# A change to a kernel

A Trainium2 kernel in raw Bass. Each change is traced through the code before it is run; then its result is given, and at the end why.

## The inputs

From the reference program:

~~~python
kernel_name = 'mk_xattn_seq_d4_seqx_r8_c029d6'
~~~

The reference program's inputs, by name, type and shape:

~~~text
x: float32 [2, 512, 128]
ctx_512: float32 [2, 32, 64]
mask_BxSxS_ik0: int32 [2, 512, 512]
mask_Bx1xS2_if1: int32 [2, 1, 32]
L0_xattn_Wq: float32 [128, 128]
L0_xattn_bq: float32 [128]
L0_xattn_Wk: float32 [64, 128]
L0_xattn_bk: float32 [128]
L0_xattn_Wv: float32 [64, 128]
L0_xattn_bv: float32 [128]
L0_xattn_Wo: float32 [128, 128]
L0_xattn_bo: float32 [128]
L1_xattn_norm_g: float32 [128]
L1_xattn_norm_b: float32 [128]
L1_xattn_sa_kv: float32 [6, 128, 2048]
L1_xattn_sa_q: float32 [6, 128, 1024]
L1_xattn_sa_ow: float32 [6, 1024, 128]
L1_xattn_sa_ob: float32 [6, 128]
L1_xattn_ca_kv: float32 [6, 64, 2048]
L1_xattn_ca_q: float32 [6, 128, 1024]
L1_xattn_ca_ow: float32 [6, 1024, 128]
L1_xattn_ca_ob: float32 [6, 128]
L1_xattn_ff_w1: float32 [6, 128, 512]
L1_xattn_ff_b1: float32 [6, 512]
L1_xattn_ff_w2: float32 [6, 512, 128]
L1_xattn_ff_b2: float32 [6, 128]
L1_xattn_pre_g: float32 [6, 128]
L1_xattn_pre_b: float32 [6, 128]
L2_xattn_Wq: float32 [128, 128]
L2_xattn_bq: float32 [128]
L2_xattn_Wk: float32 [64, 128]
L2_xattn_bk: float32 [128]
L2_xattn_Wv: float32 [64, 128]
L2_xattn_bv: float32 [128]
L2_xattn_gamma: float32 [128]
L2_xattn_beta: float32 [128]
L3_xattn_norm_g: float32 [128]
L3_xattn_norm_b: float32 [128]
L3_xattn_sa_kv: float32 [6, 128, 2048]
L3_xattn_sa_q: float32 [6, 128, 1024]
L3_xattn_sa_ow: float32 [6, 1024, 128]
L3_xattn_sa_ob: float32 [6, 128]
L3_xattn_ca_kv: float32 [6, 64, 2048]
L3_xattn_ca_q: float32 [6, 128, 1024]
L3_xattn_ca_ow: float32 [6, 1024, 128]
L3_xattn_ca_ob: float32 [6, 128]
L3_xattn_ff_w1: float32 [6, 128, 512]
L3_xattn_ff_b1: float32 [6, 512]
L3_xattn_ff_w2: float32 [6, 512, 128]
L3_xattn_ff_b2: float32 [6, 128]
L3_xattn_pre_g: float32 [6, 128]
L3_xattn_pre_b: float32 [6, 128]
~~~

## The kernel

This version passes the check below. Parts that the changes do not touch are left out, as marked.

~~~python
from contextlib import ExitStack
import concourse.bass as bass
from concourse import mybir
F32 = mybir.dt.float32
F32R = mybir.dt.float32r
I32 = mybir.dt.int32
ALU = mybir.AluOpType
ACT = mybir.ActivationFunctionType
AX = mybir.AxisListType
B = 2
S = 512
D = 128
SK = 32
DK = 64
H = 16
HD = 64
NP = H // 2
FF = 512
NL = 6
QT = S // 128
# ... lines 21 to 28 left out
FREE = 1
# ... lines 30 to 40 left out
FOLD = {"K": (23, 0), "U": (23, 2), "M0": (24, 1), "M1": (26, 2), "N0": (27, 2), "N1": (30, 2)}
FIRST = (False, True, False, True)
MIDDLE = (True, True, True, True)
LAST = (True, True, True, False)
DRAIN = (True, False, True, False)
def slots(kind, b):
    carry, own, rest, more = kind
    at = {}
    def put(where, name):
        assert where not in at
        at[where] = name
    for p in range(NP):
# ... lines 53 to 63 stand in the diff
        for name, where in REST.items():
            if name != "T0" or more:
                put(where, name)
        if b == 0 and more:
            for name, where in FOLD.items():
                put(where, name)
    return at
# ... lines 71 to 77 stand in the diff
        self.g = layer + k * NL
        self.b, self.kind = b, kind
        self.slots = slots(kind, b)
        self.order = fills(kind, b)
        first, odd, even = (len(fills(*x)) for x in ((FIRST, 0), (MIDDLE, 1), (MIDDLE, 0)))
        last, drain = len(fills(LAST, 1)), len(fills(DRAIN, 0))
        stack = len(ENTRY) + first + (NL - 1) * (odd + even) + last + drain
        base = k * stack + len(ENTRY)
        if kind == FIRST:
            self.base = base
        elif kind == MIDDLE:
            self.base = base + first + trip * (odd + even) + (odd if b == 0 else 0)
        else:
            self.base = base + first + (NL - 1) * (odd + even) + (last if kind == DRAIN else 0)
        self.entry = k * stack
        self.rb = 1 - b
        self.rg = self.g if b else self.g - 1
        rests = trip * 2 + (1 if b == 0 else 0) if kind == MIDDLE else 2 * (NL - 1) + (kind == DRAIN)
        self.norm = k * (2 + 6 * NL) + 2 + rests * 3 - (kind == DRAIN)
        self.step = (self.g * 2 + b) * STEPS
# ... lines 98 to 116 stand in the diff
        def sb(name, shape, dt=F32):
            return st.enter_context(nc.sbuf_tensor(name, shape, dt))
        def sem(name):
            return st.enter_context(nc.semaphore(name))
        t = sb("t", [128, NT, D])
        cap = sb("cap", [128, NT, S])
# ... lines 123 to 128 left out
        rows_sb = sb("rows_sb", [128, 2 * NL * 3, D])
        stats = sb("stats", [128, NT, 6])
        mv = sb("mv", [128, NT, 2])
        vpe = sb("vpe", [128, NT])
        rstd = sb("rstd", [128, NT])
        xhat = sb("xhat", [128, NT, D])
# ... lines 135 to 147 stand in the diff
        E = sb("E", [128, 2, 2, S])
        rsum = sb("rsum", [128, 2, 2, QT])
        rinv = sb("rinv", [128, 2, 2, QT])
        rx = sb("rx", [128, QT, 2, HD])
        PT = sb("PT", [128, 2, 2, KT, 128])
        Rsb = sb("Rsb", [128, S])
        OT = sb("OT", [128, S])
        ckv_sb = sb("ckv_sb", [DK, 2, NP, 128])
        cqo_sb = sb("cqo_sb", [128, 2, NP, D])
        KBD = sb("KBD", [128, NP, B, 2, SK])
        VBD = sb("VBD", [128, NP, B, 2, SK])
        Mw = sb("Mw", [128, B, H * SK])
# ... lines 160 to 164 left out
        PX = sb("PX", [128, 2, 4, 128])
# ... lines 166 to 191 left out
        SC = [st.enter_context(nc.psum_tensor(f"SC{h}", [128, S], F32)) for h in range(2)]
        TR = [st.enter_context(nc.psum_tensor(f"TR{h}", [128, 4, 128], F32)) for h in range(2)]
        O = st.enter_context(nc.psum_tensor("O", [128, S], F32))
        X = st.enter_context(nc.psum_tensor("X", [128, S], F32))
        ACC = [st.enter_context(nc.psum_tensor(f"ACC{b}", [128, QT, D], F32)) for b in range(B)]
# ... lines 197 to 209 left out
        ln_mv = sem("ln_mv")
        ln_vpe = sem("ln_vpe")
        ln_rstd = sem("ln_rstd")
# ... lines 213 to 227 stand in the diff
        turned = [sem(f"turned{h}") for h in range(2)]
        pt_ready = [sem(f"pt_ready{h}") for h in range(2)]
        pv_done = sem("pv_done")
# ... lines 231 to 242 left out
        dve_passed = sem("dve_passed")
# ... lines 244 to 246 left out
        def each_half(eng, k, half):
            half(Count(k, 0, 0, FIRST))
            with eng.Fori(0, NL - 1) as l:
                half(Count(k, l, 1, MIDDLE, l))
                half(Count(k, l + 1, 0, MIDDLE, l))
            half(Count(k, NL - 1, 1, LAST))
            half(Count(k, NL, 0, DRAIN))
        def flat(ap):
# ... lines 255 to 274 stand in the diff
                sp.dma_start(cqo_sb[:, :, :, :], cqo[bass.ds(g, 1), :, :, :, :]
                             .rearrange("o p a n d -> (o p) a n d")).then_inc(ld_c, 16)
            def ff_weights(g):
                sp.wait_ge(ff_out, FREE + g * 2)
                sp.dma_start(ffw_sb[:, :, :], ffw[bass.ds(g, 1), :, :, :]
                             .rearrange("o p a n -> (o p) a n")).then_inc(ld_ff, 16)
                sp.dma_start(cols_sb[:, :], cols[bass.ds(g, 1), :, :]
                             .rearrange("o p n -> (o p) n")).then_inc(ld_ff, 16)
            sp.dma_start(t[:, :, :], x.rearrange("b (q p) d -> p (b q) d", p=128)).then_inc(ld_in, 16)
            sp.dma_start(ctx_sb[:, :], ctx.rearrange("b m d -> (b m) d")).then_inc(ld_in, 16)
            sp.dma_start(w0_sb[:, :, :], w0).then_inc(ld_w0, 16)
            sp.dma_start(w0kv_sb[:, :, :], w0kv).then_inc(ld_w0, 16)
            sp.dma_start(cols0_sb[:, :], cols0).then_inc(ld_w0, 16)
            sp.dma_start(rows0_sb[:, :, :], rows0.partition_broadcast(128)).then_inc(ld_w0, 16)
            sp.dma_start(norm_sb[:, :, :], norms).then_inc(ld_w0, 16)
            sp.dma_start(cm_sb[:, :, :],
                         cmask.rearrange("b o m -> (b o) m").partition_broadcast(128)).then_inc(ld_mask, 16)
            sp.dma_start(cap[:, :, :].bitcast(I32), mask.rearrange("b (q p) k -> p (b q) k", p=128)).then_inc(ld_mask, 16)
            for k in range(2):
                g0 = k * NL
                if k:
                    sp.wait_ge(pv_done, g0 * 2 * STEPS)
                    sp.dma_start(w2_sb[:, :, :], w2).then_inc(ld_w2, 16)
                    sp.dma_start(w2kv_sb[:, :, :], w2kv).then_inc(ld_w2, 16)
# ... lines 299 to 305 stand in the diff
                if k == 0:
                    sp.dma_start(rows_sb[:, :, :], rows.rearrange("g a n -> (g a) n")
                                 .partition_broadcast(128)).then_inc(ld_rows, 16)
                with sp.Fori(0, NL - 1) as l:
# ... lines 310 to 316 stand in the diff
                        pair_weights((g + 1) * NP + p, p)
                ff_weights(g0 + NL - 1)
            for b in range(B):
                sp.wait_ge(res_ready[b], 2 + 6 * NL)
                sp.dma_start(out[b:b + 1, :, :].rearrange("b (q p) d -> p (b q) d", p=128),
                             tiles(t, b)).then_inc(stored, 16)
            sp.wait_ge(stored, 32)
        @block.gpsimd
        def _(pool):
            pool.memset(ident[:, :], 0.0).then_inc(const_ready, 1)
            pool.wait_ge(const_ready, 1)
            pool.affine_select(out=ident[:, :], in_=ident[:, :], compare_op=ALU.not_equal, fill=1.0,
# ... lines 329 to 333 left out
            def norm_factor(e, b, eps):
                pool.wait_ge(ln_mv, e + 1)
                pool.sem_inc(pool_passed, 1)
                pool.tensor_scalar(vpe[:, QT * b:QT * b + QT], tiles(mv, b)[:, :, 1:2].rearrange("p j o -> p (j o)"),
                                   eps, None, ALU.add).then_inc(ln_vpe, 1)
# ... lines 339 to 352 stand in the diff
                                   ALU.subtract).then_inc(tn_low[b], 1)
            def add_bias(e, b, row):
                pool.wait_ge(ln_xhat, e + 1)
                pool.sem_inc(pool_passed, 1)
                pool.tensor_tensor(tiles(t, b), tiles(t, b),
                                   rows_sb[:, bass.ds(row, 1), :].to_broadcast([128, QT, D]),
                                   ALU.add).then_inc(bias_added[b], 1)
            def half(c):
                rest = c.kind[2]
                for s in range(STEPS):
                    p, q = divmod(s, QT)
                    if q == 0 and before(c, p):
                        pool.wait_ge(rinv_ready, c.pair + p)
                        pool.sem_inc(pool_passed, 1)
                        pool.tensor_copy(rx[:, :, :, :], rinv[:, (p - 1) % 2, :, :].rearrange("p h q -> p q h")
                                         .unsqueeze(3).to_broadcast([128, QT, 2, HD])).then_inc(rx_ready, 1)
                    if rest:
# ... lines 370 to 379 stand in the diff
                    norm_factor(c.norm, rb, EPS)
                if s == NORM1:
                    add_bias(c.norm, rb, rg * 3 + 1)
                for j in range(QT):
                    if s == CROSS[j] + CROSS_SUM:
                        pool.wait_ge(x_inv, (rg * 2 + rb) * QT + j + 1)
                        pool.tensor_tensor(XB[:, j, :, :], XB[:, j, :, :],
                                           xinv[:, j, :].unsqueeze(2).to_broadcast([128, H, SK]),
                                           ALU.mult).then_inc(x_norm, 1)
                for j in range(QT):
                    if s == CROSS[j]:
                        pool.wait_ge(x_max, (rg * 2 + rb) * QT + j + 1)
                        pool.tensor_tensor(XB[:, j, :, :], XB[:, j, :, :],
                                           xmax[:, j, :].unsqueeze(2).to_broadcast([128, H, SK]),
                                           ALU.subtract).then_inc(x_sub, 1)
# ... lines 395 to 400 left out
                if s == NORM0 and more:
                    add_bias(c.norm + 2, rb, rg * 3 + 3)
                if s == SPLIT0 and more:
                    low_tn(rb, rg + 1)
            pool.wait_ge(ld_rows, 16)
            for k in range(2):
                if k:
                    pool.wait_ge(ff_out, FREE + 2 * NL)
                    pool.memset(v2[:, :, :], 0.0).then_inc(bd_zero, 1)
                    for b in range(B):
                        norm_factor(6 * NL + b, b, EPS2)
                for b in range(B):
# ... lines 413 to 423 stand in the diff
        def _(dve):
            n1 = 0
            def stage1(ins):
# ... lines 427 to 429 left out
            def read_T(dst):
                for b in range(B):
                    stage1(dve.tensor_copy(dst[:, b, :], flat(TR[b][:, :, :])))
            def queries_keys_values(cols_, v_stage):
                for b in range(B):
                    stage1(dve.tensor_scalar(q0T[:, b, :], SC[b][:, :], cols_[:, 0:1], None, ALU.add))
# ... lines 436 to 470 left out
            for b in range(B):
                dve.tensor_tensor(tiles(t, b), ACC[b][:, :, :], tiles(t, b), ALU.add).then_inc(res_ready[b], 1)
# ... lines 473 to 475 left out
            def statistics(e, b, res):
# ... lines 477 to 481 left out
                dve.sem_inc(dve_passed, 1)
# ... lines 483 to 485 left out
            def norm_tiles(e, b):
                dve.wait_ge(ln_rstd, e + 1)
                for j in range(QT * b, QT * b + QT):
                    ins = dve.tensor_scalar(xhat[:, j, :], t[:, j, :], mv[:, j, 0:1], rstd[:, j:j + 1],
                                            ALU.subtract, ALU.mult)
                ins.then_inc(ln_xhat, 1)
# ... lines 492 to 503 stand in the diff
                for s in range(STEPS):
                    p, q = divmod(s, QT)
                    n = c.step + s
                    for h in range(2 * own):
                        dve.wait_ge(scored[h], n + 1)
                        if carry or s >= 2:
                            dve.wait_ge(expd[h], n - 1)
                        dve.sem_inc(dve_passed, 1)
                        dve.tensor_tensor_reduce(Ms[:, s % 2, h, :], SC[h][:, :], cap[:, b * QT + q, :], -SCALE,
                                                 3.0e38, ALU.add, ALU.min,
                                                 nmax[:, s % 2, h:h + 1]).then_inc(capped[h], 1)
                    slot(c, s, 0)
# ... lines 516 to 521 left out
                    if q == 1 and before(c, p):
                        dve.wait_ge(pv_done, n - 1)
                        dve.wait_ge(fill_read, FREE + c.fill(f"R{p - 1}") + 1)
                        dve.tensor_tensor(OT[:, :], O[:, :], Rsb[:, :], ALU.mult).then_inc(ot_ready, 1)
# ... lines 526 to 530 left out
                    slot(c, s, 2)
                    if rest:
                        rest_of_layer(c, s)
            def slot(c, s, i):
# ... lines 535 to 544 stand in the diff
                    dve.tensor_tensor(XB[:, j, :, :], X[:, :].rearrange("p (h m) -> p h m", h=H),
                                      ccap[:, rb:rb + 1, :].to_broadcast([128, H, SK]),
                                      ALU.add).then_inc(fill_read, 1)
                    dve.wait_ge(fill_read, FREE + f + 1)
                    dve.tensor_reduce(xmax[:, j, :], XB[:, j, :, :], AX.X, ALU.max).then_inc(x_max, 1)
                if name[0] == "F" and int(name[1]) % 2:
                    m = int(name[1])
                    dve.wait_ge(fill, f + 1)
                    dve.tensor_scalar(hT[:, m, :], X[:, :], cols_sb[:, 2 + m:3 + m], 0.0,
                                      ALU.add, ALU.max).then_inc(fill_read, 1)
            def rest_of_layer(c, s):
                rb, rg, k, more = c.rb, c.rg, c.k, c.kind[3]
# ... lines 557 to 563 left out
                for j in range(QT):
                    if s == CROSS[j] + CROSS_SUM:
                        dve.wait_ge(x_exp, tile + j + 1)
                        dve.tensor_reduce(xsum[:, j, :], XB[:, j, :, :], AX.X, ALU.add).then_inc(x_sum, 1)
# ... lines 568 to 575 left out
                if s == FF_DONE:
                    dve.wait_ge(ff_out, FREE + rg * 2 + rb + 1)
# ... lines 578 to 582 left out
            for k in range(2):
                g0 = k * NL
                if k:
# ... lines 586 to 606 left out
                    for b in range(B):
                        statistics(6 * NL + b, b, 1 + 3 * NL)
                        norm_tiles(6 * NL + b, b)
                    dve.wait_ge(ln_xhat, 6 * NL + 2)
                    stage1(dve.tensor_tensor(xhat[:, :, :], xhat[:, :, :],
                                             rows2_sb[:, 1:2, :].to_broadcast([128, NT, D]), ALU.mult))
                    dve.wait_ge(dve1, base + 14)
                    for b in range(B):
                        dve.tensor_tensor(tiles(t, b), tiles(xhat, b), rows2_sb[:, 2:3, :].to_broadcast([128, QT, D]),
                                          ALU.add).then_inc(res_ready[b], 1)
                e = k * (2 + 6 * NL)
                for b in range(B):
# ... lines 619 to 640 stand in the diff
                               bias=bias).then_inc(fill_read, 1)
            def normed_high(b, f, k):
                normed(b, f, norm_sb[:, k, 0:1], norm_sb[:, k, 1:2])
                act.wait_ge(fill_read, FREE + f + 1)
                act.activation(tnh[:, b, :], tnT[:, b, :], ACT.Copy).then_inc(tn_high[b], 1)
            def fold_out(name, f):
                act.wait_ge(fill, f + 1)
                if name in "KU":
                    for h in range(2):
                        bd = KBD if name == "K" else VBD
                        ins = act.activation(bd[HD * h:HD * h + HD, :, :, h, :], X[HD * h:HD * h + HD, :]
                                             .rearrange("p (n b m) -> p n b m", n=NP, b=B), ACT.Copy)
# ... lines 653 to 658 left out
                ins.then_inc(fill_read, 1)
            def half(c):
                carry, own, rest, more = c.kind
                for s in range(STEPS):
                    p, q = divmod(s, QT)
                    n = c.step + s
                    def exponentials(h):
                        act.wait_ge(capped[h], FREE + n + 1)
# ... lines 667 to 671 left out
                    slot(c, s, 0)
                    if own:
                        exponentials(0)
                    slot(c, s, 1)
# ... lines 676 to 681 stand in the diff
                        act.wait_ge(turned[0], n)
                        if carry or s >= 3:
                            act.wait_ge(pv_done, n - 2)
# ... lines 685 to 696 stand in the diff
                f = c.fill(name) if name != " " else None
# ... lines 698 to 703 stand in the diff
                if name == "T1":
                    normed(rb, f, norm_sb[:, k, 0:1], norm_sb[:, k, 1:2])
                if name == "T2":
# ... lines 707 to 710 left out
                if name[0] == "P":
                    j = int(name[1])
                    act.wait_ge(fill, f + 1)
                    if j >= 2:
                        act.wait_ge(x_out, (rg * 2 + rb) * QT + j - 1)
                    act.activation(flat(PX[:, j % 2, :, :]), X[:, :], ACT.Copy).then_inc(fill_read, 1)
                if name[0] == "F" and int(name[1]) % 2 == 0:
                    m = int(name[1])
                    act.wait_ge(fill, f + 1)
                    act.activation(hT[:, m, :], X[:, :], ACT.Relu,
                                   bias=cols_sb[:, 2 + m:3 + m]).then_inc(fill_read, 1)
# ... lines 722 to 728 left out
            for k in range(2):
                if k:
                    act.wait_ge(dve1, 18 + 9)
                    act.activation(p2[:, :], X[0:B * SK, :], ACT.Exp, scale=SCALE1, bias=m2[:, 0:1],
                                   accum_out=z2[:, 0:1]).then_inc(act1, 1)
# ... lines 734 to 746 stand in the diff
                        fold_out(name, at + f)
                each_half(act, k, half)
        @block.tensor
        def _(pe):
            for free in (*capped, *pt_ready, fill_read):
                pe.sem_inc(free, FREE)
            def three(out_, wh, wl, mh, ml):
                pe.matmul(out_, wh, ml, start=True, stop=False)
                pe.matmul(out_, wl, mh, start=False, stop=False)
                return pe.matmul(out_, wh, mh, start=False, stop=True)
            def turn_tokens(src):
# ... lines 758 to 774 left out
            for j in range(NT):
                b, q = divmod(j, QT)
                mm = pe.matmul(X[:, j * SK:j * SK + SK], q0T[:, b, q * 128:q * 128 + 128],
                               k0T[:, b * SK:b * SK + SK], start=True, stop=True)
            mm.then_inc(pe1, 1)
            pe.wait_ge(dve1, 13)
            for j in range(NT):
                b, q = divmod(j, QT)
                mm = pe.transpose(TR[b][0:B * SK, q, :], p0[:, j, :], ident[:, :])
            mm.then_inc(pe1, 1)
            pe.wait_ge(dve1, 15)
            for b in range(B):
                mm = pe.matmul(SC[b][:, :], v0[:, :], p0T[:, b, :], start=True, stop=True)
            mm.then_inc(pe1, 1)
            pe.wait_ge(dve1, 17)
            for j in range(NT):
                b, q = divmod(j, QT)
                mm = pe.matmul(ACC[b][:, q, :], a0T[:, b, q * 128:q * 128 + 128], w0_sb[:, 1, :],
                               start=True, stop=True)
            mm.then_inc(pe1, 1)
            def turn_normed(f, e, b):
                pe.wait_ge(fill_read, FREE + f)
                pe.wait_ge(ln_xhat, e + 1)
# ... lines 798 to 814 stand in the diff
                if name == "K":
                    pe.wait_ge(ld_c, (g + 1) * 32)
                if name in "KU":
                    for n in range(NP):
                        mm = pe.matmul(X[:, n * 64:n * 64 + 64], ckv_sb[:, "KU".index(name), n, :], ctxT[:, :],
                                       start=True, stop=True)
                elif name[0] == "M":
                    for m in range(4):
                        n = int(name[1]) * 4 + m
                        mm = pe.matmul(X[:, m * 128:m * 128 + 128], cqo_sb[:, 0, n, :],
                                       KBD[:, n, :, :, :].rearrange("p b h m -> p (b h m)"), start=True, stop=True)
                else:
                    for n in range(NP):
                        mm = pe.matmul(X[64 * (n % 2):64 * (n % 2) + 64, (n // 2) * D:(n // 2) * D + D],
                                       VBD[:, n, int(name[1]), :, :].rearrange("p h m -> p (h m)"),
                                       cqo_sb[:, 1, n, :], start=True, stop=True)
                mm.then_inc(fill, 1)
            def half(c):
                carry, own, rest, more = c.kind
                g, b = c.g, c.b
                for s in range(STEPS):
                    p, q = divmod(s, QT)
# ... lines 837 to 855 stand in the diff
                        times_v(c, s)
                    if rest:
                        rest_of_layer(c, s)
                    slot(c, s, 1)
                    if (s > 0 and own) or (s == 0 and carry):
                        for h in range(2):
                            pe.wait_ge(expd[h], n)
                            pe.wait_ge(pt_ready[h], FREE + n - 1)
                            for m in range(KT):
                                mm = pe.transpose(TR[h][:, m, :], E[:, (s - 1) % 2, h, m * 128:m * 128 + 128],
                                                  ident[:, :])
                            mm.then_inc(turned[h], 1)
                    slot(c, s, 2)
            def slot(c, s, i):
                name = c.slots.get((s, i), " ")
                if name == " ":
                    return
                f = c.fill(name)
# ... lines 874 to 894 stand in the diff
                    for m in range(QT):
                        mm = pe.transpose(X[:, m * 128:m * 128 + 128],
                                          rx[:, m, :, :].rearrange("p h d -> p (h d)"), ident[:, :])
                    mm.then_inc(fill, 1)
                if name[0] == "T":
                    turn_normed(f, c.norm + {"T1": 0, "T2": 1, "T0": 2}[name], rb)
                if name[0] == "S":
                    j = int(name[1])
                    pe.wait_ge(fill_read, FREE + f)
                    pe.matmul(X[:, :], tnT[:, rb, j * 128:j * 128 + 128], Mw[:, rb, :], start=True,
                              stop=True).then_inc(fill, 1)
                if name[0] == "P":
                    j = int(name[1])
                    pe.wait_ge(x_norm, (rg * 2 + rb) * QT + j + 1)
                    pe.wait_ge(fill_read, FREE + f)
                    xb = XB[:, j, :, :].rearrange("p h m -> p (h m)")
                    for m in range(4):
                        mm = pe.transpose(X[:, m * 128:m * 128 + 128], xb[:, m * 128:m * 128 + 128], ident[:, :])
                    mm.then_inc(fill, 1)
                if name[0] == "F":
# ... lines 915 to 917 left out
                    pe.wait_ge(fill_read, FREE + f)
                    pe.matmul(X[:, :], ffw_sb[:, 0, m * 128:m * 128 + 128], tnT[:, rb, :], start=True,
                              stop=True).then_inc(fill, 1)
                if name in FOLD:
                    fold_context(name, f, g)
            def times_v(c, s):
                n = c.step + s - 2
                p, q = divmod(s - 2, QT)
                if q == 0 and (p > 0 or c.kind[0]):
                    pe.wait_ge(ot_ready, c.pair + p)
                for h in range(2):
                    pe.wait_ge(pt_ready[h], FREE + n + 1)
                for m in range(KT):
                    for h in range(2):
                        mm = pe.matmul(O[HD * h:HD * h + HD, q * 128:q * 128 + 128],
                                       V[:, p % 2, m, HD * h:HD * h + HD], PT[:, s % 2, h, m, :],
                                       start=(m == 0), stop=(m == KT - 1))
                mm.then_inc(pv_done, 1)
            def rest_of_layer(c, s):
                rb, rg = c.rb, c.rg
                for j in range(QT):
                    if s == CROSS_OUT[j]:
                        pe.wait_ge(fill_read, FREE + c.fill(f"P{j}") + 1)
                        for m in range(4):
                            mm = pe.matmul(ACC[rb][:, j, :], PX[:, j % 2, m, :], Nw[:, rb, m, :],
                                           start=(m == 0), stop=(m == 3))
                        mm.then_inc(x_out, 1)
                if s == FF_OUT:
                    pe.wait_ge(fill_read, FREE + c.fill(f"F{NF - 1}") + 1)
                if 0 <= s - FF_OUT < 2:
                    for q in range(2 * (s - FF_OUT), 2 * (s - FF_OUT) + 2):
                        for m in range(NF):
                            mm = pe.matmul(ACC[rb][:, q, :], hT[:, m, q * 128:q * 128 + 128],
                                           ffw_sb[:, 1, m * 128:m * 128 + 128], start=(m == 0), stop=(m == NF - 1))
                    if s == FF_OUT + 1:
                        mm.then_inc(ff_out, 1)
            for k in range(2):
                if k:
                    d1 = 18
                    for b in range(B):
                        pe.wait_ge(res_ready[b], 1 + 3 * NL)
# ... lines 959 to 963 left out
                    for b in range(B):
                        mm = pe.matmul(X[SK * b:SK * b + SK, :], k0T[:, SK * b:SK * b + SK], q0T[:, b, :],
                                       start=True, stop=True)
                    mm.then_inc(pe1, 1)
                    pe.wait_ge(dve1, d1 + 11)
                    for j in range(NT):
                        b, q = divmod(j, QT)
                        mm = pe.matmul(ACC[b][:, q, :], p2[:, q * 128:q * 128 + 128], v2[:, b, :],
                                       start=True, stop=True)
                    mm.then_inc(pe1, 1)
# ... lines 974 to 988 stand in the diff
def kernel(**inputs):
    import numpy as np
    import concourse.bacc as bacc
    from concourse.bass_utils import run_bass_kernel_spmd
    a = {k: np.asarray(v) for k, v in inputs.items()}
    stacks = ("L1_xattn_", "L3_xattn_")
# ... lines 995 to 1004 stand in the diff
    arrays = {
        "x": a["x"], "ctx": a["ctx_512"], "mask": a["mask_BxSxS_ik0"], "cmask": a["mask_Bx1xS2_if1"],
        "w0": np.stack([a["L0_xattn_Wq"], a["L0_xattn_Wo"]], 1),
        "w0kv": np.stack([a["L0_xattn_Wk"], a["L0_xattn_Wv"]], 1),
        "w2": a["L2_xattn_Wq"][:, None, :],
        "w2kv": np.stack([a["L2_xattn_Wk"], a["L2_xattn_Wv"]], 1),
        "rows0": np.stack([a["L0_xattn_bv"], a["L0_xattn_bo"]]),
# ... lines 1012 to 1018 stand in the diff
        "cols": np.concatenate([both("pre_g")[:, :, None], both("pre_b")[:, :, None],
                                both("ff_b1").reshape(G, NF, 128).transpose(0, 2, 1)], 2),
        "rows": np.stack([both("sa_ob"), both("ca_ob"), both("ff_b2")], 1),
        "norms": np.stack([np.stack([a[s + "norm_g"], a[s + "norm_b"]], 1) for s in stacks], 1),
    }
    arrays = {k: np.ascontiguousarray(v) for k, v in arrays.items()}
    nc = bacc.Bacc("TRN2", target_bir_lowering=False, num_devices=1)
    aps = {k: nc.dram_tensor(k, v.shape, mybir.dt.from_np(v.dtype), kind="ExternalInput").ap()
           for k, v in arrays.items()}
    out = nc.dram_tensor("out", (B, S, D), F32, kind="ExternalOutput").ap()
    build(nc, out=out, **aps)
    r = run_bass_kernel_spmd(nc, [arrays], core_ids=[0])
    return r.results[0]["out"]
~~~

## The check

Each version is built for the chip and then run in the instruction-level simulator with its race detector on. The run must end, and the outputs must be finite and agree with the reference within bounds. A version can fail by a data race, a semaphore race, a deadlock, NaN or inf, wrong values, a read of memory that it has not written, or a refusal by the build. The simulator fills memory that was never written with NaN and refuses most reads of bytes that still belong to an earlier tile.

## Change 1, to the kernel above

~~~diff
--- before.py
+++ after.py
@@ -53,11 +53,12 @@
         s = p * QT
         if own:
             put((s, 0), f"V{p}")
-            if p < NP - 1 if b == 0 else p == NP - 1 and more:
-                put((s, 2), f"A{p + 1}")
-            if p < NP - 1 or more:
-                put((s + 1, 2), f"H{p + 1}0")
-                put((s + 2, 0), f"H{p + 1}1")
+            if p < NP - 1:
+                for i, (q, slot) in enumerate(((0, 2), (1, 1), (1, 2), (2, 0))):
+                    put((s + q, slot), f"Y{p + 1}{i}")
+            elif more:
+                for i, (q, slot) in enumerate(((1, 1), (1, 2), (2, 0), (3, 0))):
+                    put((s + q, slot), f"Y{p + 1}{i}")
         if (p > 0 or carry) and (own or p == 0):
             put((s + 1, 0), f"R{p - 1}")
     if rest:
@@ -71,7 +72,7 @@
 def fills(kind, b):
     at = slots(kind, b)
     return [at[where] for where in sorted(at)]
-ENTRY = ["A0", "T00", "H00", "H01", "T01", *FOLD]
+ENTRY = ["T00", "Y00", "Y01", "Y02", "Y03", "T01", *FOLD]
 class Count:
     def __init__(self, k, layer, b, kind, trip=0):
         self.k, self.layer = k, layer
@@ -98,19 +99,9 @@
         self.pair = (self.g * 2 + b) * NP
     def fill(self, name):
         return self.base + self.order.index(name)
-    def split(self, name=None):
-        splits = [x for x in self.order if x[0] in "AH"]
-        odd, even = (sum(x[0] in "AH" for x in fills(MIDDLE, b)) for b in (1, 0))
-        last = sum(x[0] in "AH" for x in fills(LAST, 1))
-        stack = 3 + even + (NL - 1) * (odd + even) + last
-        before = self.k * stack + 3 + self.layer * (odd + even) + self.b * even
-        assert stack % 2 == 0 and (odd + even) % 2 == 0
-        return before + (splits.index(name) if name else 0)
-    def buffer(self, name):
-        splits = [x for x in self.order if x[0] in "AH"]
-        even = sum(x[0] in "AH" for x in fills(MIDDLE, 0))
-        return (3 + self.b * even + splits.index(name)) % 2
-def build(nc, x, ctx, mask, cmask, w0, w0kv, w2, w2kv, rows0, rows2, cols0, cols2, wqk, wvo, ckv, cqo, ffw, cols, rows,
+    def keys(self, p, h):
+        return (self.pair + p) * 2 + h
+def build(nc, x, ctx, mask, cmask, w0, w0kv, w2, w2kv, rows0, rows2, cols0, cols2, wqkvo, ckv, cqo, ffw, cols, rows,
           norms, out):
     st = ExitStack()
     with st:
@@ -135,13 +126,13 @@
         tnT = sb("tnT", [128, B, S])
         tnh = sb("tnh", [128, B, S], F32R)
         tnl = sb("tnl", [128, B, S], F32R)
-        wqk_sb = sb("wqk_sb", [HD, NP, 2, 2, D])
-        wvo_sb = sb("wvo_sb", [128, NP, 2, 128])
-        Ah = sb("Ah", [128, NP, 2, D], F32R)
-        Al = sb("Al", [128, NP, 2, D], F32R)
+        w_sb = sb("w_sb", [128, NP, 4, 128])
+        Wh = sb("Wh", [128, 2, 4, 2, HD], F32R)
+        Wl = sb("Wl", [128, 2, 4, 2, HD], F32R)
         raw = sb("raw", [128, 2, S])
-        Hh = sb("Hh", [128, 2, 2, S], F32R)
-        Hl = sb("Hl", [128, 2, 2, S], F32R)
+        Qs = sb("Qs", [128, 2, 2, S], F32R)
+        Kh = sb("Kh", [128, 2, 2, S], F32R)
+        Kl = sb("Kl", [128, 2, 2, S], F32R)
         V = sb("V", [128, 2, KT, 128])
         Ms = sb("Ms", [128, 2, 2, S])
         nmax = sb("nmax", [128, 2, 2])
@@ -213,15 +204,17 @@
         ln_xhat = sem("ln_xhat")
         tn_high = [sem(f"tn_high{b}") for b in range(B)]
         tn_low = [sem(f"tn_low{b}") for b in range(B)]
-        ld_wqk = sem("ld_wqk")
-        ld_wvo = sem("ld_wvo")
+        ld_w = sem("ld_w")
         ld_c = sem("ld_c")
         ld_ff = sem("ld_ff")
         ld_rows = sem("ld_rows")
         fill = sem("spare_filled")
         fill_read = sem("spare_read")
-        split_hi = sem("split_hi")
-        split_lo = sem("split_lo")
+        q_hi = sem("q_hi")
+        k_hi = sem("k_hi")
+        k_lo = sem("k_lo")
+        w_hi = sem("w_hi")
+        w_lo = sem("w_lo")
         scored = [sem(f"scored{h}") for h in range(2)]
         capped = [sem(f"capped{h}") for h in range(2)]
         expd = [sem(f"expd{h}") for h in range(2)]
@@ -255,20 +248,22 @@
             return ap.rearrange("p a d -> p (a d)")
         def tiles(a, b):
             return a[:, QT * b:QT * b + QT, :]
+        def twice(p):
+            return w_sb[:, p % NP, 0:2, :].rearrange("p a (h d) -> p (a h) d", h=2).unsqueeze(2) \
+                .to_broadcast([128, 4, 2, HD])
+        def weights_ahead(c, p):
+            return p + 2 if c.kind[1] and (p + 2 < NP or c.kind[3]) else None
         def before(c, p):
             carry, own, _, _ = c.kind
             return (p > 0 or carry) and (own or p == 0)
         @block.sync
         def _(sp):
             sp.sem_inc(ff_out, FREE)
-            def attention_weights(g):
-                sp.dma_start(wqk_sb[:, :, :, :, :], wqk[bass.ds(g, 1), :, :, :, :, :]
-                             .rearrange("o p n a h d -> (o p) n a h d")).then_inc(ld_wqk, 16)
             def pair_weights(it, p, first=False):
                 if not first:
-                    sp.wait_ge(ld_wvo, it * 16)
-                sp.dma_start(wvo_sb[:, p, :, :], wvo[bass.ds(it, 1), :, :, :]
-                             .rearrange("o p a d -> (o p) a d")).then_inc(ld_wvo, 16)
+                    sp.wait_ge(ld_w, it * 16)
+                sp.dma_start(w_sb[:, p, :, :], wqkvo[bass.ds(it, 1), :, :, :]
+                             .rearrange("o p a d -> (o p) a d")).then_inc(ld_w, 16)
             def cross_weights(g):
                 sp.dma_start(ckv_sb[:, :, :, :], ckv[bass.ds(g, 1), :, :, :, :]
                              .rearrange("o p a n d -> (o p) a n d")).then_inc(ld_c, 16)
@@ -299,7 +294,6 @@
                     sp.dma_start(cols2_sb[:, :], cols2).then_inc(ld_w2, 16)
                     sp.dma_start(rows2_sb[:, :, :], rows2.partition_broadcast(128)).then_inc(ld_w2, 16)
                     sp.wait_ge(projected, g0 * 2 * NP)
-                attention_weights(g0)
                 for p in range(NP):
                     pair_weights(g0 * NP + p, p, k == 0 and p == 0)
                 cross_weights(g0)
@@ -310,7 +304,6 @@
                     g = l + g0
                     ff_weights(g)
                     sp.wait_ge(scored[0], (g * 2 + 1) * STEPS)
-                    attention_weights(g + 1)
                     cross_weights(g + 1)
                     for p in range(NP):
                         sp.wait_ge(projected, (g * 2 + 1) * NP + p + 1)
@@ -339,14 +332,14 @@
                 pool.wait_ge(ln_vpe, e + 1)
                 pool.tensor_tensor(rstd[:, QT * b:QT * b + QT], vpe[:, QT * b:QT * b + QT],
                                    neghalf[:, QT * b:QT * b + QT], ALU.pow).then_inc(ln_rstd, 1)
-            def low(dst, hi, i, split):
-                pool.wait_ge(split_hi, split + 1)
-                pool.tensor_tensor(dst, raw[:, i, 0:dst.shape[1]], hi.bitcast(F32),
-                                   ALU.subtract).then_inc(split_lo, 1)
-            def low_A(p, i, split):
-                low(flat(Al[:, p % NP, :, :]), flat(Ah[:, p % NP, :, :]), i, split)
-            def low_H(p, h, i, split):
-                low(Hl[:, p % 2, h, :], Hh[:, p % 2, h, :], i, split)
+            def low_keys(c, p, h):
+                pool.wait_ge(k_hi, c.keys(p, h) + 1)
+                pool.tensor_tensor(Kl[:, p % 2, h, :], raw[:, h, :], Kh[:, p % 2, h, :].bitcast(F32),
+                                   ALU.subtract).then_inc(k_lo, 1)
+            def low_weights(pair, p):
+                pool.wait_ge(w_hi, pair + 1)
+                pool.tensor_tensor(Wl[:, p % 2, :, :, :], twice(p), Wh[:, p % 2, :, :, :].bitcast(F32),
+                                   ALU.subtract).then_inc(w_lo, 1)
             def low_tn(b, g):
                 pool.wait_ge(tn_high[b], g + 1)
                 pool.tensor_tensor(tnl[:, b, :], tnT[:, b, :], tnh[:, b, :].bitcast(F32),
@@ -370,10 +363,10 @@
                         rest_of_layer(c, s)
                     for i in range(3):
                         name = c.slots.get((s, i), " ")
-                        if name[0] == "A":
-                            low_A(int(name[1]), c.buffer(name), c.split(name))
-                        if name[0] == "H":
-                            low_H(int(name[1]), int(name[2]), c.buffer(name), c.split(name))
+                        if name[0] == "Y" and int(name[2]) % 2:
+                            low_keys(c, int(name[1]), int(name[2]) // 2)
+                    if q == 3 and weights_ahead(c, p):
+                        low_weights(c.pair + p + 2, p + 2)
             def rest_of_layer(c, s):
                 rb, rg, more = c.rb, c.rg, c.kind[3]
                 if s == SELF_DONE:
@@ -413,11 +406,12 @@
                     e = k * (2 + 6 * NL) + b
                     norm_factor(e, b, EPS)
                     add_bias(e, b, k * NL * 3)
-                first = Count(k, 0, 0, FIRST).split() - 3
-                low_A(0, 0, first)
+                c = Count(k, 0, 0, FIRST)
+                for p in range(2):
+                    low_weights(c.pair + p, p)
                 low_tn(0, k * NL)
                 for h in range(2):
-                    low_H(0, h, (1 + h) % 2, first + 1 + h)
+                    low_keys(c, 0, h)
                 low_tn(1, k * NL)
                 each_half(pool, k, half)
         @block.vector
@@ -492,12 +486,18 @@
             def residual(b, sub):
                 dve.wait_ge(bias_added[b], sub + 1)
                 dve.tensor_tensor(tiles(t, b), ACC[b][:, :, :], tiles(t, b), ALU.add).then_inc(res_ready[b], 1)
-            def product(width, i, split, f, first=False):
-                dve.wait_ge(fill, f + 1)
-                if not first:
-                    dve.wait_ge(split_lo, split - 1)
-                    dve.sem_inc(dve_passed, 1)
-                dve.tensor_copy(raw[:, i, 0:width], X[:, 0:width]).then_inc(fill_read, 1)
+            def queries_or_keys(c, p, i, f, first=False):
+                h = i // 2
+                if i % 2:
+                    dve.wait_ge(fill, f + 1)
+                    if not first:
+                        dve.wait_ge(k_lo, c.keys(p, h) - 1)
+                        dve.sem_inc(dve_passed, 1)
+                    dve.tensor_copy(raw[:, h, :], X[:, :]).then_inc(fill_read, 1)
+                else:
+                    dve.wait_ge(q_hi, c.keys(p, h) + 1)
+                    dve.tensor_tensor(Qs[HD:128, p % 2, h, :], X[HD:128, :], Qs[HD:128, p % 2, h, :].bitcast(F32),
+                                      ALU.subtract).then_inc(fill_read, 1)
             def half(c):
                 carry, own, rest, more = c.kind
                 b, rb, rg, k = c.b, c.rb, c.rg, c.k
@@ -535,10 +535,8 @@
                 name = c.slots.get((s, i), " ")
                 rb = c.rb
                 f = c.fill(name) if name != " " else None
-                if name[0] == "A":
-                    product(2 * D, c.buffer(name), c.split(name), f)
-                if name[0] == "H":
-                    product(S, c.buffer(name), c.split(name), f)
+                if name[0] == "Y":
+                    queries_or_keys(c, int(name[1]), int(name[2]), f)
                 if name[0] == "S":
                     j = int(name[1])
                     dve.wait_ge(fill, f + 1)
@@ -619,22 +617,22 @@
                     statistics(e + b, b, g0 * 3 + 1 + k)
                     norm_tiles(e + b, b)
                 at = Count(k, 0, 0, FIRST).entry
-                first = Count(k, 0, 0, FIRST).split() - 3
-                product(2 * D, 0, first, at + ENTRY.index("A0"), k == 0)
-                for h in range(2):
-                    product(S, (1 + h) % 2, first + 1 + h, at + ENTRY.index(f"H0{h}"), k == 0 and h == 0)
+                for i in range(4):
+                    queries_or_keys(Count(k, 0, 0, FIRST), 0, i, at + ENTRY.index(f"Y0{i}"), k == 0)
                 each_half(dve, k, half)
         @block.scalar
         def _(act):
             act.wait_ge(dve1, 9)
             act.activation(s0[:, :, :], s0[:, :, :], ACT.Exp, scale=SCALE1).then_inc(act1, 1)
-            def high(dst, src, f):
+            def high_queries(p, h, f):
+                act.wait_ge(fill, f + 1)
+                act.activation(Qs[:, p % 2, h, :], X[:, :], ACT.Copy).then_inc(q_hi, 1)
+            def high_keys(p, h, f):
                 act.wait_ge(fill_read, FREE + f + 1)
-                act.activation(dst, src, ACT.Copy).then_inc(split_hi, 1)
-            def high_A(p, i, f):
-                high(flat(Ah[:, p % NP, :, :]), raw[:, i, 0:2 * D], f)
-            def high_H(p, h, i, f):
-                high(Hh[:, p % 2, h, :], raw[:, i, :], f)
+                act.activation(Kh[:, p % 2, h, :], raw[:, h, :], ACT.Copy).then_inc(k_hi, 1)
+            def high_weights(load, p):
+                act.wait_ge(ld_w, (load + 1) * 16)
+                act.activation(Wh[:, p % 2, :, :, :], twice(p), ACT.Copy).then_inc(w_hi, 1)
             def normed(b, f, scale, bias):
                 act.wait_ge(fill, f + 1)
                 act.activation(tnT[:, b, :], X[:, :], ACT.Identity, scale=scale,
@@ -676,6 +674,7 @@
                     if own:
                         exponentials(1)
                     highs(c, s, 0)
+                    highs(c, s, 1)
                     if rest:
                         rest_of_layer(c, s)
                     if (s > 0 and own) or (s == 0 and carry):
@@ -685,12 +684,12 @@
                         act.activation(PT[:, (s - 1) % 2, 0, :, :], TR[0][:, :, :], ACT.Copy).then_inc(pt_ready[0], 1)
                     slot(c, s, 2)
                     highs(c, s, 2)
+                    if q == 3 and weights_ahead(c, p):
+                        high_weights((c.g if p + 2 < NP else c.g + c.b) * NP + (p + 2) % NP, p + 2)
             def highs(c, s, i):
                 name = c.slots.get((s, i), " ")
-                if name[0] == "A":
-                    high_A(int(name[1]), c.buffer(name), c.fill(name))
-                if name[0] == "H":
-                    high_H(int(name[1]), int(name[2]), c.buffer(name), c.fill(name))
+                if name[0] == "Y" and int(name[2]) % 2:
+                    high_keys(int(name[1]), int(name[2]) // 2, c.fill(name))
             def slot(c, s, i):
                 name = c.slots.get((s, i), " ")
                 rb, rg, k = c.rb, c.rg, c.k
@@ -698,6 +697,8 @@
                 if name[0] == "V":
                     act.wait_ge(fill, f + 1)
                     act.activation(flat(V[:, int(name[1]) % 2, :, :]), X[:, :], ACT.Copy).then_inc(fill_read, 1)
+                if name[0] == "Y" and int(name[2]) % 2 == 0:
+                    high_queries(int(name[1]), int(name[2]) // 2, f)
                 if name[0] == "R":
                     act.wait_ge(fill, f + 1)
                     act.activation(Rsb[:, :], X[:, :], ACT.Copy).then_inc(fill_read, 1)
@@ -734,13 +735,13 @@
                 at = Count(k, 0, 0, FIRST).entry
                 if k == 0:
                     act.wait_ge(ld_w0, 80)
+                for p in range(2):
+                    high_weights(k * NL * NP + p, p)
                 for f, name in enumerate(ENTRY):
-                    if name == "A0":
-                        high_A(0, 0, at + f)
-                    elif name[0] == "T":
+                    if name[0] == "T":
                         normed_high(int(name[2]), at + f, k)
-                    elif name[0] == "H":
-                        high_H(0, int(name[2]), (1 + int(name[2])) % 2, at + f)
+                    elif name[0] == "Y":
+                        (high_keys if int(name[2]) % 2 else high_queries)(0, int(name[2]) // 2, at + f)
                     else:
                         if name == "K":
                             act.wait_ge(bd_zero, 3)
@@ -798,17 +799,10 @@
                 for q in range(QT):
                     ins = pe.transpose(X[:, q * 128:q * 128 + 128], xhat[:, QT * b + q, :], ident[:, :])
                 ins.then_inc(fill, 1)
-            def fold_qk(g, f, p):
-                if p % NP == 0:
-                    pe.wait_ge(ld_wqk, (g + 1) * 16)
+            def queries_or_keys(f, b, p, i):
+                j = (i % 2) * 2 + i // 2
                 pe.wait_ge(fill_read, FREE + f)
-                for h in range(2):
-                    mm = pe.matmul(X[:, h * D:h * D + D], wqk_sb[:, p % NP, 1, h, :], wqk_sb[:, p % NP, 0, h, :],
-                                   start=True, stop=True)
-                mm.then_inc(fill, 1)
-            def keys(f, b, p, h):
-                pe.wait_ge(fill_read, FREE + f)
-                three(X[:, :], Ah[:, p % NP, h, :], Al[:, p % NP, h, :], tnh[:, b, :],
+                three(X[:, :], *(w[:, p % 2, j, :, :].rearrange("p a d -> p (a d)") for w in (Wh, Wl)), tnh[:, b, :],
                       tnl[:, b, :]).then_inc(fill, 1)
             def fold_context(name, f, g):
                 pe.wait_ge(fill_read, FREE + f)
@@ -837,19 +831,20 @@
                     n = c.step + s
                     for h in range(2 * own):
                         pe.wait_ge(capped[h], FREE + n)
-                        if s == 0:
-                            pe.wait_ge(tn_low[b], g + 1)
                         if q == 0:
-                            pe.wait_ge(split_lo, c.split(f"H{p}{h}") + 1 if p else c.split() - 1 + h)
-                        three(SC[h][:, :], tnh[:, b, q * 128:q * 128 + 128], tnl[:, b, q * 128:q * 128 + 128],
-                              Hh[:, p % 2, h, :], Hl[:, p % 2, h, :]).then_inc(scored[h], 1)
+                            pe.wait_ge(fill_read, FREE + (c.fill(f"Y{p}{2 * h}") + 1 if p else c.fill("V0")))
+                            pe.wait_ge(k_lo, c.keys(p, h) + 1)
+                        for K in (Kh, Kl):
+                            mm = pe.matmul(SC[h][:, :], Qs[:, p % 2, h, q * 128:q * 128 + 128], K[:, p % 2, h, :],
+                                           start=(K is Kh), stop=(K is Kl))
+                        mm.then_inc(scored[h], 1)
                     slot(c, s, 0)
                     if q == 2 and before(c, p):
                         pb = b if p > 0 else 1 - b
                         lp = (p - 1) % NP
                         pe.wait_ge(ot_ready, c.pair + p)
                         for m in range(QT):
-                            mm = pe.matmul(ACC[pb][:, m, :], OT[:, m * 128:m * 128 + 128], wvo_sb[:, lp, 1, :],
+                            mm = pe.matmul(ACC[pb][:, m, :], OT[:, m * 128:m * 128 + 128], w_sb[:, lp, 3, :],
                                            start=(lp == 0 and m == 0), stop=(lp == NP - 1), skip_group_check=True)
                         mm.then_inc(projected, 1)
                     if (own and s >= 2) or (carry and s < 2):
@@ -874,21 +869,20 @@
                 rb, rg, b, g = c.rb, c.rg, c.b, c.g
                 p = s // QT
                 if name[0] == "V":
-                    pe.wait_ge(ld_wvo, (g * NP + p + 1) * 16)
+                    pe.wait_ge(ld_w, (g * NP + p + 1) * 16)
                     pe.wait_ge(fill_read, FREE + f)
                     for m in range(KT):
                         mm = pe.matmul(X[:, m * 128:m * 128 + 128], tnT[:, b, m * 128:m * 128 + 128],
-                                       wvo_sb[:, p, 0, :], start=True, stop=True)
+                                       w_sb[:, p, 2, :], start=True, stop=True)
                     mm.then_inc(fill, 1)
-                if name[0] == "A":
-                    fold_qk(g + b, f, p + 1)
-                if name[0] == "H":
+                if name[0] == "Y":
                     nb = b if p < NP - 1 else 1 - b
-                    if p == NP - 1:
-                        pe.wait_ge(tn_low[nb], g + b + 1)
-                    if f"A{p + 1}" in c.order:
-                        pe.wait_ge(split_lo, c.split(f"A{p + 1}") + 1)
-                    keys(f, nb, p + 1, int(name[2]))
+                    i = int(name[2])
+                    if i == 0:
+                        pe.wait_ge(w_lo, c.pair + p + 2)
+                        if p == NP - 1:
+                            pe.wait_ge(tn_low[nb], g + b + 1)
+                    queries_or_keys(f, nb, p + 1, i)
                 if name[0] == "R":
                     pe.wait_ge(rx_ready, c.pair + p)
                     pe.wait_ge(fill_read, FREE + f)
@@ -974,15 +968,13 @@
                 g0 = k * NL
                 at = Count(k, 0, 0, FIRST).entry
                 for f, name in enumerate(ENTRY):
-                    if name == "A0":
-                        fold_qk(g0, at + f, 0)
-                    elif name[0] == "T":
+                    if name[0] == "T":
                         turn_normed(at + f, k * (2 + 6 * NL) + int(name[2]), int(name[2]))
-                    elif name[0] == "H":
-                        if name == "H00":
+                    elif name[0] == "Y":
+                        if name == "Y00":
                             pe.wait_ge(tn_low[0], g0 + 1)
-                            pe.wait_ge(split_lo, Count(k, 0, 0, FIRST).split() - 2)
-                        keys(at + f, 0, 0, int(name[2]))
+                            pe.wait_ge(w_lo, Count(k, 0, 0, FIRST).pair + 1)
+                        queries_or_keys(at + f, 0, 0, int(name[2]))
                     else:
                         fold_context(name, at + f, g0)
                 each_half(pe, k, half)
@@ -995,10 +987,9 @@
     def both(name):
         return np.concatenate([a[s + name] for s in stacks])
     G = 2 * NL
-    wqT = both("sa_q").transpose(0, 2, 1).reshape(G, NP, 2, HD, D)
-    wkT = both("sa_kv")[:, :, :H * HD].transpose(0, 2, 1).reshape(G, NP, 2, HD, D)
-    wv = both("sa_kv")[:, :, H * HD:].reshape(G, D, NP, 128).transpose(0, 2, 1, 3).reshape(G * NP, D, 128)
-    wo = both("sa_ow").reshape(G * NP, 128, D)
+    wq, wk, wv = (w.reshape(G, D, NP, 128).transpose(0, 2, 1, 3)
+                  for w in (both("sa_q"), both("sa_kv")[:, :, :H * HD], both("sa_kv")[:, :, H * HD:]))
+    wo = both("sa_ow").reshape(G, NP, 128, D)
     cqT = both("ca_q").transpose(0, 2, 1).reshape(G, NP, 128, D)
     co = both("ca_ow").reshape(G, NP, 128, D)
     w2f = both("ff_w2").reshape(G, NF, 128, D).transpose(0, 2, 1, 3).reshape(G, 128, NF * D)
@@ -1012,7 +1003,7 @@
         "rows2": np.stack([a["L2_xattn_bv"], a["L2_xattn_gamma"], a["L2_xattn_beta"]]),
         "cols0": np.stack([a["L0_xattn_bq"], a["L0_xattn_bk"]], 1),
         "cols2": np.stack([a["L2_xattn_bq"], a["L2_xattn_bk"]], 1),
-        "wqk": np.stack([wqT, wkT], 2).transpose(0, 4, 1, 2, 3, 5), "wvo": np.stack([wv, wo], 2),
+        "wqkvo": np.stack([wq, wk, wv, wo], 3).reshape(G * NP, 128, 4, 128),
         "ckv": both("ca_kv").reshape(G, DK, 2, NP, 128),
         "cqo": np.stack([cqT, co], 1).transpose(0, 3, 1, 2, 4),
         "ffw": np.stack([both("ff_w1"), w2f], 2),
~~~

### Trace

1. The hunks, in order.
- `slots`/`ENTRY`: A and H fills of bank `X` become four Y fills per pair.
- `Count`: `keys(p,h) = (pair+p)*2+h` replaces `split` and `buffer`.
- Buffers: `w_sb`, `Wh`, `Wl`, `Qs`, `Kh`, `Kl`. Semaphores: `ld_w`, `q_hi`, `k_hi`, `k_lo`, `w_hi`, `w_lo`.
- `twice`, `weights_ahead`; SP loads one `w_sb[:, p]` per pair and loses `attention_weights`.
- Pool: `low_keys`, `low_weights`.
- DVE: `queries_or_keys` writes `raw` or `Qs[64:128]`.
- ACT: `high_queries`, `high_keys`, `high_weights`, `highs(c, s, 1)`.
- PE: Y projections, two score matmuls into `SC[h]`, the `s == 0` wait on `tn_low` removed.
- Host: `wqkvo`.

2. Space per partition. Removed: 16+8+8+8+8+8 = 56 KiB. Added: `w_sb` 16, `Wh` and `Wl` 4 each, `Qs`, `Kh`, `Kl` 8 each = 48 KiB. SBUF use falls by 8 KiB; PSUM is untouched.

3. Does `put` collide? For p<7 the Y fills sit at (4p,2), (4p+1,1), (4p+1,2), (4p+2,0); for p=7 at (29,1), (29,2), (30,0), (31,0). V holds (4p,0) and R holds (4p+1,0). `FOLD` holds (23,0), (23,2), (24,1), (26,2), (27,2), (30,2), none of which is a Y place. (4p,2) held A beside `REST` in the old b=0 half. The places (4p+1,1) and (31,0) are new, and `REST` is left out.

4. Arithmetic. The host stacks on axis 3 to [G, NP, D, 4, 128]: index 0 Wq, 1 Wk, 2 Wv, 3 Wo, which matches `w_sb[:, p, 2, :]` for V and `w_sb[:, lp, 3, :]` for the projection. `twice` orders (a h) as q0, q1, k0, k1, and `j = (i % 2) * 2 + i // 2` maps i = 0,1,2,3 to q0, k0, q1, k1. The readers use `h = i // 2` with odd i for keys. Each head's 64 columns are doubled, so `X` rows 0-63 and 64-127 are equal. `Qs` gets the high part on all rows, then rows 64-127 become `X - hi`. Contracting 128 rows against `Kh` and then `Kl` gives (qh+ql)·(kh+kl), the full score, with `start` on the first matmul only.

5. Operands. Pool touches only `raw`, `w_sb`, `Wh`, `Wl`, `Kh`, `Kl`, all SBUF. The DVE subtract has one PSUM input; the Trainium skill, "PSUM — Partial Sum Buffer", allows one tensor input from PSUM. All three operands start at partition 64. Each matmul output is 512 fp32, one bank. `twice` has three free dims, one with step 0, on the source side only. On a DVE write of float32r the Trainium skill does not say.

6. Bank `X` with two readers on a query fill. ACT: `act.wait_ge(fill, f + 1)`, copy, `q_hi`. DVE: `dve.wait_ge(q_hi, c.keys(p, h) + 1)`, subtract, `fill_read`. The reads are serial, `fill_read` rises once per fill, and PE's `pe.wait_ge(fill_read, FREE + f)` holds the next write behind both. On a key fill only DVE reads `X`.

7. Counts per stack. `w_hi`/`w_lo`: entry 2, eleven halves with `more` give 8 each, LAST gives p=0..5, so 2+88+6 = 96, equal to `pair` = 6·2·8 at k=1. `q_hi`, `k_hi`, `k_lo`: 2+11·16+14 = 192 = `keys(0,0)` at k=1. In FIRST at p=0, PE waits `w_lo` ≥ 2, met by the entry pairs. At p=1 it waits for 3, made at step 3 by `low_weights(2, 2)`. At p=7 it waits for 9, made at step 27. `keys(8,h)` = 16+h is the next half's `keys(0,h)`. Each semaphore has one incrementing engine.

8. Reuse of `Wh`/`Wl[p % 2]`. ACT overwrites at step 4p+3; PE last read that half for Y{p}3 during pair p-1. ACT already passed `high_keys`' wait on `fill_read` for that fill, which follows PE's `fill`. The Trainium skill, "TensorE: Matmul & The Clock Gate", states that matmuls end in program order, so the increment on the last covers all three. Pool's earlier read of `Wh` precedes `w_lo`, which PE awaited before Y{p}0. `Wl` is rewritten behind `w_hi`.

9. Reuse of `w_sb[p]`. SP overwrites after `projected` ≥ (2g+1)·8+p+1. The ACT and Pool reads for that pair precede `w_lo`, then PE's Y wait, then the projection that increments `projected`. For g=0, b=1, p=6 the load index is (0+1)·8+0 = 8 and ACT waits `ld_w` ≥ 144; SP issued it after projection 9, at step 6 of the same half. For b=0 the index stays in layer g. One DMA is in flight on `ld_w` at a time through `sp.wait_ge(ld_w, it * 16)`. Pool's read inherits the load through `w_hi`.

10. `raw`, `Qs`, `Kh`, `Kl`. `raw[:, h]` is rewritten after `k_lo` ≥ keys-1, which is the same head's previous `low_keys`, itself behind `k_hi`; at k=0 entry nothing precedes, at k=1 the waits are 191 and 192. Buffers (p+1)%2 were last read by the scores up to step 4p-1; every writer sits behind a `fill` from a later matmul. Before the scores, `fill_read` ≥ FREE+fill(Y{p}{2h})+1 covers both halves of `Qs`, and `k_lo` ≥ keys+1 covers `Kl` and `Kh`. At p=0, `c.fill("V0")` is `base`, so all earlier fills, Y8x or ENTRY's, are read.

11. The removed `tn_low[b]` wait. Y1..Y7 and V still read `tnh`, `tnl`, `tnT` of b. FIRST is covered by `pe.wait_ge(tn_low[0], g0 + 1)` in ENTRY. A b=0 half waits `tn_low[1]` ≥ g+1 at (29,1), and a b=1 half waits `tn_low[0]` ≥ g+2, exactly what the following half needs.

12. Cycles. Step 4p+1, for 0 < p < 7: PE's slot 1 needs only R read, which ACT does in slot 0. `highs(c, s, 1)` waits for DVE's copy of Y1, and PE's transposes need `expd` ≥ n and `pt_ready` ≥ FREE+n-1 from earlier steps, so nothing there waits on the blocked ACT. Pool's `low_weights` ends step 4p+3 and feeds (4p+4,2), except at p=6, where it feeds Y80 at (29,1); `rx_ready` follows it and feeds (4p+5,0). At entry ACT waits `ld_w` ≥ 16 and 32 for k=0, 784 and 800 for k=1, where SP needs `projected` ≥ 96 from DRAIN. Pool's order, weights, `low_tn(0)`, keys, `low_tn(1)`, follows ENTRY. DVE's handling of slot 1 and the step of T0 lie in lines left out.

13. Weighing. The printed lines show no fault: counts agree across both stacks, each new buffer is written before its first read, and each reuse has a chain of waits. The riskiest new access is the in-place DVE subtract on `Qs[HD:128]` with its second read of `X`, closed by `dve.wait_ge(q_hi, c.keys(p, h) + 1)`. The remaining doubt is the unseen `REST` table, DVE's slot 1 and the float32r write. The version should pass.

Verdict before the run: it passes the check (chance of passing: 73 in 100).

### Result

The version passed the check.

## Why change 1 passed

A near version failed with a data race:

~~~text
RaceCondition: Serialization hazard (Pool instruction with Q7 core 0 reading SBUF partitions 64-79 then Pool instruction with Q7 core 4 reading SBUF partitions 64-79): the earlier instruction is Pool instruction #21 and engine Pool is only synchronized with Pool instructions through #20 when the current instruction issues; two Q7 cores both reading, or both writing, the same 16 SBUF partitions at the same time can corrupt data and hang the Pool engine (seen on trn2 hardware). Make the Pool engine wait for the earlier instruction's completion before it issues the current one.
Earlier instruction:
[cut]
~~~

From that version to this one (the hunks that bear on the fault; 11 others are left out):

~~~diff
--- before.py
+++ after.py
@@ -332,13 +333,8 @@
                 pool.tensor_tensor(rstd[:, QT * b:QT * b + QT], vpe[:, QT * b:QT * b + QT],
                                    neghalf[:, QT * b:QT * b + QT], ALU.pow).then_inc(ln_rstd, 1)
-            def low_product(p, i, split):
-                h, keys = divmod(i, 2)
-                pool.wait_ge(split_hi, split + 1)
-                if keys:
-                    pool.tensor_tensor(Kl[:, p % 2, h, :], raw[:, i % 2, :], Kh[:, p % 2, h, :].bitcast(F32),
-                                       ALU.subtract).then_inc(split_lo, 1)
-                else:
-                    pool.tensor_tensor(Qs[HD:128, p % 2, h, :], raw[HD:128, i % 2, :],
-                                       Qs[HD:128, p % 2, h, :].bitcast(F32), ALU.subtract).then_inc(split_lo, 1)
+            def low_keys(c, p, h):
+                pool.wait_ge(k_hi, c.keys(p, h) + 1)
+                pool.tensor_tensor(Kl[:, p % 2, h, :], raw[:, h, :], Kh[:, p % 2, h, :].bitcast(F32),
+                                   ALU.subtract).then_inc(k_lo, 1)
             def low_weights(pair, p):
                 pool.wait_ge(w_hi, pair + 1)
@@ -492,10 +487,16 @@
                 dve.wait_ge(bias_added[b], sub + 1)
                 dve.tensor_tensor(tiles(t, b), ACC[b][:, :, :], tiles(t, b), ALU.add).then_inc(res_ready[b], 1)
-            def product(i, split, f, first=False):
-                dve.wait_ge(fill, f + 1)
-                if not first:
-                    dve.wait_ge(split_lo, split - 1)
-                    dve.sem_inc(dve_passed, 1)
-                dve.tensor_copy(raw[:, i % 2, :], X[:, :]).then_inc(fill_read, 1)
+            def queries_or_keys(c, p, i, f, first=False):
+                h = i // 2
+                if i % 2:
+                    dve.wait_ge(fill, f + 1)
+                    if not first:
+                        dve.wait_ge(k_lo, c.keys(p, h) - 1)
+                        dve.sem_inc(dve_passed, 1)
+                    dve.tensor_copy(raw[:, h, :], X[:, :]).then_inc(fill_read, 1)
+                else:
+                    dve.wait_ge(q_hi, c.keys(p, h) + 1)
+                    dve.tensor_tensor(Qs[HD:128, p % 2, h, :], X[HD:128, :], Qs[HD:128, p % 2, h, :].bitcast(F32),
+                                      ALU.subtract).then_inc(fill_read, 1)
             def half(c):
                 carry, own, rest, more = c.kind
~~~

The easiest place to break is the low half of the queries, the one new elementwise operation that starts at partition 64. This version gives it to DVE: `dve.tensor_tensor(Qs[HD:128, p % 2, h, :], X[HD:128, :], ...)`, behind `dve.wait_ge(q_hi, c.keys(p, h) + 1)`. That wait orders it after ACT's write of `Qs` and ACT's read of bank `X`. The new Pool work, `low_keys` and `low_weights`, starts at partition 0.

The near version ran the subtract on Pool: `pool.tensor_tensor(Qs[HD:128, ...], raw[HD:128, i % 2, :], ...)`. Q7 cores are counted from the operand's start partition, so core 0 reads partitions 64-79 there, while core 4 reads them in a full-width instruction. The message names core 0 first and core 4 second, and gives the rule: two cores must not read the same 16 partitions at once, a hazard seen on trn2. The pair is likely the query subtract at i=0 and the key subtract at i=1. The wait between them, `pool.wait_ge(split_hi, split + 1)`, counts ACT's copies only; none is on `split_lo`. The Trainium skill, "GPSIMD Engine Reference", states that a core starts the next Pool instruction once its own share ends. The key subtract also stands in the passing kernel as `low_keys`, where no printed Pool neighbour starts at partition 64. A chip run: not run.

The trace in hindsight. Steps 6, 7 and 10 decided it: the `q_hi` wait, and counts that recompute to 2+88+6 = 96 and 2+176+14 = 192. Step 5 checked Pool's operands for memory only, not for start partition, so the hazard that the near version met was never examined; it is closed because the partition-64 subtract runs on DVE. Steps 3 and 12 rested on left-out lines (`REST`, DVE's slot 1, the step of T0), and step 5 left the float32r write open. The pass settles these for the build and the simulator: no collision in `put`, no hang, and the write is accepted.

To carry over. When a change adds an elementwise operation on a partition range that does not start at 0, check which engine runs it. On Pool, compare its start partition with those of its Pool neighbours and look for a wait by which Pool knows the earlier instruction complete, or an explicit drain.
